# A change to a kernel

A Trainium2 kernel in raw Bass. Each change is traced through the code before it is run; then its result is given, and at the end why.

## The inputs

From the reference program:

~~~python
kernel_name = 'mk_xattn_ffn_d2_seqx_r4_9eacf6'
~~~

The reference program's inputs, by name, type and shape:

~~~text
x: float32 [8, 100, 256]
ctx_768: float32 [8, 361, 192]
mask_BxS2_bf1: bool [8, 361]
L0_xattn_Wq: float32 [256, 256]
L0_xattn_bq: float32 [256]
L0_xattn_Wk: float32 [192, 256]
L0_xattn_bk: float32 [256]
L0_xattn_Wv: float32 [192, 256]
L0_xattn_bv: float32 [256]
L0_xattn_Wo: float32 [256, 256]
L0_xattn_bo: float32 [256]
L0_ffn_Wg: float32 [256, 8]
L0_ffn_bg: float32 [8]
L0_ffn_W1: float32 [8, 256, 1024]
L0_ffn_b1: float32 [8, 1024]
L0_ffn_W2: float32 [8, 1024, 256]
L0_ffn_b2: float32 [8, 256]
L1_xattn_g_norm: float32 [256]
L1_xattn_Wq: float32 [256, 512]
L1_xattn_Wkv: float32 [192, 1024]
L1_xattn_null_kv: float32 [2, 64]
L1_xattn_q_scale: float32 [64]
L1_xattn_k_scale: float32 [64]
L1_xattn_Wo: float32 [512, 256]
L1_xattn_g_out: float32 [256]
L1_ffn_router_w: float32 [64, 256]
L1_ffn_e_bias: float32 [64]
L1_ffn_Wg: float32 [64, 256, 128]
L1_ffn_Wu: float32 [64, 256, 128]
L1_ffn_Wd: float32 [64, 128, 256]
L1_ffn_SWg: float32 [256, 256]
L1_ffn_SWu: float32 [256, 256]
L1_ffn_SWd: float32 [256, 256]
~~~

## The kernel

This version passes the check below. Parts that the changes do not touch are left out, as marked.

~~~python
import numpy as np
import concourse.bass as bass
from concourse import mybir
F32 = mybir.dt.float32
F32R = mybir.dt.float32r
I32 = mybir.dt.int32
U32 = mybir.dt.uint32
U8 = mybir.dt.uint8
ACT = mybir.ActivationFunctionType
ALU = mybir.AluOpType
AX = mybir.AxisListType
P = 128
B, NQ, D = 8, 100, 256
NKV, DC = 361, 192
DCC = DC // 2
DREST = DC - 128
FULL, TAIL = 2, NKV - 2 * P
EPS = 1e-5
# ... lines 19 to 22 left out
NPB = 4
SLOT_V = 3 * 512
def build(nc, a):
    sb = nc.alloc_sbuf_tensor
    sem = nc.alloc_semaphore
    psum = nc.alloc_psum_tensor("psum", [P, 8, 512], F32)
    x = sb("x", [NQ, B + 1, D], F32)
    ident = sb("ident", [P, P], F32)
    ones_row = sb("ones_row", [1, P], F32)
    eps_col = sb("eps_col", [P, 1], F32)
    stats = sb("stats", [NQ, B + 1, 6], F32)
    mv = sb("mv", [NQ, B, 2], F32)
    rstd = sb("rstd", [NQ, B], F32)
    std = sb("std", [NQ, B], F32)
# ... lines 37 to 42 left out
    qm_at = nc.sbuf_base
# ... lines 44 to 54 left out
    o_tok = sb("o_tok", [NQ, 512], F32)
# ... lines 56 to 61 left out
    CTX0 = B + 1
    xn = sb("xn", [NQ, D], F32)
    xnT = sb("xnT", [P, 2, NQ], F32)
# ... lines 65 to 116 left out
    top_weight = sb("top_weight", [NQ, B], F32)
# ... lines 118 to 129 left out
    HD1, SCALE1 = 64, 8.0
    FLT_MAX = float(np.finfo(np.float32).max)
    flat = lambda t: t[:, :, :].rearrange("p a b -> p (a b)")
    two = lambda v: v[:, 0:1024].rearrange("p (c n) -> p c n", c=2)
    wk1, wv1 = (two(vals_arena[:, 6 * SLOT_V + k * 1024:]) for k in range(2))
    wk1_high, wk1_low, wv1_high, wv1_low = (
        two(nc.alloc_sbuf_tensor_at(n, [P, 1024], F32R, offset=qm_at + 4 * 1024 * k)[:, :])
        for k, n in enumerate(("wk1_high", "wk1_low", "wv1_high", "wv1_low")))
    ctxT_full = nc.alloc_sbuf_tensor_at("ctxT_full", [P, 2, NKV], F32, offset=qm_at + 4 * 1024 * 4)
# ... lines 139 to 144 stand in the diff
    ctxT_high, ctxT_low = ([nc.alloc_sbuf_tensor_at(f"ctxT_{n}{p}", [P, 2, NKV], F32R, offset=at[p])
                            for p in range(2)] for n, at in (
        ("high", (ctxT_at, probs_at + 4 * (3 * D + 2 * (NKV + 3)))),
        ("low", (probs_at + 4 * 3 * D, probsT1_at))))
    mask_bias = [flat(ctx_nat[p])[0:NQ, 0:NKV + 1] for p in range(2)]
    wo1 = sb("wo1", [P, 4, D], F32)
    g_norm = sb("g_norm", [NQ, D], F32)
    g_out = sb("g_out", [NQ, D], F32)
    turn = sb("turn", [NQ, NPB], F32)
    pool_turn = sb("pool_turn", [1, 1], F32)
    flt_max = sb("flt_max", [NQ, 1], F32)
    mask_u8 = sb("mask_u8", [NQ, B + 1, NKV], U8)
    null_row = sb("null_row", [P, HD1], F32)
    null_col = sb("null_col", [P, 1], F32)
    null_ss = sb("null_ss", [P, 1], F32)
    q_scale_col = sb("q_scale_col", [P, 1], F32)
    k_scale_col = sb("k_scale_col", [P, 1], F32)
    q1_scale = sb("q1_scale", [P, 1], F32)
    key_ss = sb("key_ss", [P, 3, 8], F32)
    q_ss = sb("q_ss", [NQ, 8], F32)
    row_max = sb("row_max", [NQ, B], F32)
# ... lines 166 to 219 left out
    ln_stats, ln_std = sem("ln_stats"), sem("ln_std")
# ... lines 221 to 223 left out
    ctxT_in_psum, ctxT_ready = sem("ctxT_in_psum"), sem("ctxT_ready")
    xn_ready, xnT_in_psum, xnT_ready = sem("xn_ready"), sem("xnT_in_psum"), sem("xnT_ready")
# ... lines 226 to 244 left out
    y_gathered = [sem(f"y_gathered{p}") for p in range(2)]
    x2_added, x2_step = sem("x2_added"), sem("x2_step")
    w1x_high, w1x_split = sem("w1x_high"), sem("w1x_split")
    ctxT_split = sem("ctxT_split")
# ... lines 249 to 255 left out
    v1_in_psum = sem("v1_in_psum")
    v1_stored = sem("v1_stored")
    q1_in_psum = sem("q1_in_psum")
    k1_squared = sem("k1_squared")
    k1_ss = sem("k1_ss")
    k1_norm = sem("k1_norm")
    k1_inv = sem("k1_inv")
    k1_scaled = sem("k1_scaled")
    q1_squared = sem("q1_squared")
    q1_factor = sem("q1_factor")
    q1_ss = sem("q1_ss")
    q1_norm = sem("q1_norm")
    q1_inv = sem("q1_inv")
    q1_scaled = sem("q1_scaled")
    kT1_stored = sem("kT1_stored")
    kT1_in_psum = sem("kT1_in_psum")
    k1_in_psum = sem("k1_in_psum")
    qT1_stored = sem("qT1_stored")
    qT1_in_psum = sem("qT1_in_psum")
# ... lines 275 to 324 left out
    NK1 = NKV + 1
# ... lines 326 to 343 left out
            s.stats_ready = sem("L1_stats_ready")
    A1 = Attn1()
    ctxT_ps = psum[0:DCC, 0:2, 0:NKV]
    ctxT1_ps = psum[:, 0:2, 0:NKV]
    k_ps = psum[:, 2:4, 0:NKV]
    v_ps = psum[:, 4:6, :].rearrange("p a (t n) -> p (a t) n", t=2)
    xnT_ps = psum[:, 6, 0:2 * NQ].rearrange("p (c n) -> p c n", c=2)
# ... lines 351 to 357 stand in the diff
    o_ps = psum[:, 6, 0:4 * NQ].rearrange("p (g n) -> p g n", g=4)
    y_ps = psum[:, 7, :]
    rows = [P, P, TAIL]
    rows1 = [P, P, TAIL + 1]
    def sp_load0(sp):
        sp.dma_start(x[:, 1:B + 1, :], a["x"].rearrange("b q d -> q b d")).then_inc(x_loaded, 16)
        sp_ctx(sp, 0, 0)
# ... lines 365 to 374 left out
        for dst, src in (
            (wo0[:, :, :], a["L0_xattn_Wo"].rearrange("(c p) n -> p c n", p=P)),
            (bo0_rows, a["L0_xattn_bo"].rearrange("(o n) -> o n", o=1).broadcast_to([NQ, D])),
        ):
            sp.dma_start(dst, src).then_inc(wo0_loaded, 16)
    def sp_ctx(sp, b, p):
# ... lines 381 to 383 left out
        sp.dma_start(ctx_nat[p][0:TAIL, FULL, 0:DC], src[FULL * P:NKV, :]).then_inc(ctx_loaded[p], 16)
    def sp_ctx1(sp, b, p):
        sp_ctx(sp, b, p)
        src = a["ctx_768"][b][:, P:DC]
        sp.dma_start(ctx_nat[p][:, 0:FULL, DC:2 * P], src[0:FULL * P, :].rearrange("(t p) d -> p t d", p=P)
                     ).then_inc(ctx_loaded[p], 16)
        sp.dma_start(ctx_nat[p][0:TAIL, FULL, DC:2 * P], src[FULL * P:NKV, :]).then_inc(ctx_loaded[p], 16)
    def sp_project0(sp):
        with sp.Fori(1, B // 2) as i:
            for p in range(2):
                sp.wait_ge(ctxT_in_psum, 2 * i + p - 1)
                sp_ctx(sp, 2 * i + p, p)
        sp.wait_ge(ctxT_in_psum, B - 1)
        sp.sem_inc(ctx_loaded[0], 32)
    def pool_consts(pool):
        nc.gpsimd.memset(ident[:, :], 0.0).then_inc(consts_ready, 1)
        nc.gpsimd.memset(headmask[:, :], 1.0).then_inc(consts_ready, 1)
        nc.gpsimd.memset(eps_col[:, :], EPS).then_inc(consts_ready, 1)
# ... lines 402 to 422 left out
    def mark(ins):
        dve_steps[0] += 1
        ins.then_inc(dve_step, 1)
    def marked(dve):
        dve.wait_ge(dve_step, dve_steps[0])
    def step(dve, ins):
        mark(ins)
        marked(dve)
    def dve_ln_finish(dve, n_std):
        for b in range(B):
            nc.vector.bn_aggr(mv[:, b, :], stats[:, b + 1, :]).then_inc(ln_stats, 1)
        dve.wait_ge(ln_std, n_std)
        step(dve, nc.vector.reciprocal(rstd[:, :], std[:, :]))
    def act_std(act, k):
        act.wait_ge(ln_stats, B * (k + 1))
        act.wait_ge(consts_ready, N_FIRST)
        nc.scalar.activation(std[:, :], mv[:, :, 1], ACT.Sqrt, bias=eps_col[0:NQ, :]).then_inc(ln_std, 1)
    def dve_project0(dve):
        dve.wait_ge(consts_ready, N_HEADMASK)
        step(dve, nc.vector.tensor_reduce(parity[:, :], headmask[:, :].rearrange("p (i r) -> p r i", r=2), AX.X, ALU.max))
        nc.vector.tensor_scalar(parity[:, :], parity[:, :], SCALE0, None, ALU.mult).then_inc(parity_ready, 1)
# ... lines 444 to 498 left out
    def act_project0(act):
# ... lines 500 to 509 left out
        with act.Fori(0, B // 2) as i:
            for p in range(2):
                b = 2 * i + p
                act.wait_ge(k_in_psum, b + 1)
                for m in range(2):
                    nc.scalar.activation(A0.kT[:, m, bass.ds(b * NKV, NKV)], k_ps[:, m, :], ACT.Identity,
                                         bias=bk0[:, m:m + 1]).then_inc(k_stored, 1)
                take_ctx(b + 1, 1 - p)
                act.wait_ge(q_in_psum, b + 1)
                for m in range(2):
                    for r in range(2):
                        nc.scalar.activation(q0_all[:, r, m, bass.ds(b * NQ, NQ)], q_ps[:, m, :], ACT.Identity,
                                             bias=bq0m[:, r, m:m + 1], scale=parity[:, r:r + 1]).then_inc(q_stored, 1)
# ... lines 523 to 534 left out
    def pe_attend0(pe):
        def scores(m):
            if m > 0:
                pe.wait_ge(A0.clipped, 2 * m)
            b, c, heads = quad0(m)
            for strip, r in heads:
                at = slice(32 * strip, 32 * strip + 32)
# ... lines 542 to 553 left out
        def weighted(m):
            b, c, heads = quad0(m)
# ... lines 556 to 558 left out
            for t in range(3):
                for strip, r in heads:
                    h = head0(c, strip, r)
                    at = 32 * (h % 4)
# ... lines 563 to 600 left out
    def act_attend0(act):
        def exps(n):
            act.wait_ge(A0.clamped, 2 * n + 2)
            for hh in range(2):
                row = probs[:, n % NPB, hh, 0:NKV]
# ... lines 606 to 645 left out
    def dve_attend0(dve):
# ... lines 647 to 657 left out
        def normalise(b):
            dve.wait_ge(A0.tok_ready, b + 1)
            heads = y_ps[0:NQ, :].rearrange("q (h e) -> q h e", e=32)
# ... lines 661 to 665 left out
        def add(b):
# ... lines 667 to 733 left out
    def dve_gate(dve):
# ... lines 735 to 751 left out
        each = back.unsqueeze(1).broadcast_to([NQ, B, E0])
# ... lines 753 to 756 left out
        nc.vector.tensor_tensor(logits[:, :, :], logits[:, :, :], top, ALU.subtract).then_inc(g_centred, 1)
# ... lines 758 to 774 left out
        before = route_a[:, :].rearrange("p (b e k) -> p b e k", b=B, e=E0)
# ... lines 776 to 785 left out
    def act_gate(act):
        act.wait_ge(ln_stats, 2 * B)
        nc.scalar.activation(std[:, B - 1:B], mv[:, B - 1:B, 1], ACT.Sqrt, bias=eps_col[0:NQ, :]).then_inc(ln_std, 1)
        for k in range(B // 2):
            act.wait_ge(xnT_in_psum, B + 2 * k + 2)
            nc.scalar.activation(xnT0[:, :, 2 * k * NQ:2 * (k + 1) * NQ].rearrange("p c (b n) -> p b c n", b=2),
                                 xnT_all_ps[k], ACT.Copy).then_inc(xnT_ready, 2)
        act.wait_ge(g_centred, 1)
        nc.scalar.activation(logits[:, :, :], logits[:, :, :], ACT.Exp).then_inc(g_exp, 1)
    def pe_gate(pe):
        pe.wait_ge(gate_loaded, 32)
        pe.wait_ge(A0.added, B)
        for b in range(B):
            pe.wait_ge(xn_ready, B + b + 1)
# ... lines 800 to 802 left out
            last.then_inc(xnT_in_psum, 1)
        for b in range(B):
            pe.wait_ge(xnT_ready, B + 2 * (b // 2) + 2)
# ... lines 806 to 812 left out
    def pool_dispatch(pool):
        pool.wait_ge(slots_ready, 2)
        pool.wait_ge(xn_ready, 2 * B)
        pool.wait_ge(xs_cleared, 32)
        for b in range(B):
            nc.gpsimd.indirect_dma_start(
                out=xs_dram, out_offset=bass.IndirectOffsetOnAxis(ap=slot[:, b:b + 1], axis=0),
                in_=xn_all[:, b, :], in_offset=None).then_inc(xs_scattered, 16)
    def split_ctx1(pool, n, p):
        pool.wait_ge(ctxT_ready, n)
        nc.gpsimd.tensor_tensor(ctxT_low[p][:, :, :], ctxT_full[:, :, :], ctxT_high[p][:, :, :].bitcast(F32), ALU.subtract
                                ).then_inc(ctxT_split, 1)
    def pool_project1(pool):
        pool.wait_ge(ys_stored, 16 * all_blocks(pool) + 16)
        nc.gpsimd.tensor_tensor(pool_turn[:, :], ones_row[0:1, 0:1], ones_row[0:1, 0:1], ALU.mult)
        def gather(b):
            nc.gpsimd.indirect_dma_start(
                out=y_tok[:, b % 2, :], out_offset=None, in_=ys_dram,
                in_offset=bass.IndirectOffsetOnAxis(ap=slot[:, b:b + 1], axis=0)).then_inc(y_gathered[b % 2], 16)
# ... lines 832 to 838 stand in the diff
    def all_blocks(e):
        return e.value_load(per_expert_i[0:1, 2, E0 - 1:E0], min_val=E0, max_val=NBLK)
    def each_block(e, run):
        def within(n):
            return nc.s_assert_within(n, 0, NBLK - 1, skip_runtime_bounds_check_because=
                                      "all experts take NBLK blocks at most")
        e.wait_ge(slots_ready, 1)
        with e.Fori(0, E0 // 2) as i:
            for p in range(2):
                blocks = e.value_load(per_expert_i[0:1, 0, bass.ds(2 * i + p, 1)], min_val=1, max_val=MAXB)
                first = e.value_load(per_expert_i[0:1, 1, bass.ds(2 * i + p, 1)], min_val=0, max_val=NBLK - 1)
                run(first, i, p, True)
                with e.If(blocks > 1):
                    run(within(first + 1), i, p, False)
                    with e.If(blocks > 2):
                        with e.Fori(2, MAXB) as k:
                            with e.If(blocks > k):
                                run(within(first + k), i, p, False)
    def sp_experts(sp):
# ... lines 858 to 865 left out
        def block(n, i, p, first):
# ... lines 867 to 872 left out
            sp.dma_start(ys_dram[bass.ds(n * P, P), :], ys_rows).then_inc(ys_stored, 16)
# ... lines 874 to 876 left out
    def transpose_ctx1(pe, p, loaded):
        pe.wait_ge(ctx_loaded[p], 32 * (B // 2 + 1 - p) + 2 * loaded)
        for t in range(3):
            cols = slice(t * P, t * P + rows[t])
            nc.tensor.transpose(ctxT1_ps[:, 0, cols], ctx_nat[p][0:rows[t], t, 0:P], ident[0:rows[t], 0:rows[t]])
            last = nc.tensor.transpose(ctxT1_ps[:, 1, cols], ctx_nat[p][0:rows[t], t, P:2 * P], ident[0:rows[t], 0:rows[t]])
        last.then_inc(ctxT_in_psum, 1)
    def pe_experts(pe):
# ... lines 885 to 912 left out
        pe.wait_ge(ctxT_split, 1)
        pe.sem_inc(ys_ready, 1)
        pe.wait_ge(biases_loaded, 32)
        nc.tensor.transpose(b1_ps, b1_rows[:, :], ident[0:E0 * HC, 0:E0 * HC]).then_inc(b1_in_psum, 1)
        take_rows(0)
        each_block(pe, block)
    def take_ctx1(act, n, p, first=False):
        act.wait_ge(ctxT_in_psum, n)
        if not first:
            act.wait_ge(ctxT_split, n - 1 - CTX0)
        nc.scalar.activation(ctxT_full[:, :, :], ctxT1_ps, ACT.Copy)
        nc.scalar.activation(ctxT_high[p][:, :, :], ctxT1_ps, ACT.Copy).then_inc(ctxT_ready, 1)
    def act_experts(act):
        def load_rows(n):
            act.dma_start(xs_rows, xs_dram[bass.ds(n * P, P), :]).then_inc(xs_loaded, 16)
        def block(n, i, p, first):
            if first:
                act.wait_ge(b1_ready, 2 * i + p + 2)
            for half in range(2):
                act.wait_ge(hidden_in_psum, 2 * n + half + 1)
                for m in range(4 * half, 4 * half + 4):
                    last = nc.scalar.activation(hT[:, m, :], hid_ps[half][:, m % 4, :], ACT.Silu,
                                                bias=b1_col[p][:, m:m + 1])
# ... lines 936 to 944 left out
    def dve_experts(dve):
# ... lines 946 to 948 left out
        def block(n, i, p, first):
            take_rows(n + 1)
            if first:
                nc.vector.tensor_copy(b1_col[1 - p], b1_all[:, bass.ds(2 * i + p + 1, 1), :]).then_inc(b1_ready, 1)
            dve.wait_ge(ys_in_psum, n + 1)
            dve.wait_ge(ys_stored, 16 * n + 16)
            nc.vector.tensor_tensor(ys_rows, ys_ps, b2_all[:, bass.ds(2 * i + p, 1), :].rearrange("p e d -> p (e d)"),
                                    ALU.add).then_inc(ys_ready, 1)
# ... lines 957 to 962 left out
        dve.sem_inc(ys_stored, 16)
        take_rows(0)
        each_block(dve, block)
        nc.vector.memset(turn[:, 0:1], 0.0).then_inc(experts_taken, 1)
# ... lines 967 to 986 left out
    def sp_load1_weights(sp):
        sp.wait_ge(A0.added, B)
        for p in range(2):
            sp_ctx1(sp, p, p)
        for w, at in ((wk1, 0), (wv1, 512)):
            src = a["L1_xattn_Wkv"][:, at:at + 512]
            sp.dma_start(w[:, 0, :], src[0:P, :]).then_inc(w1x_loaded, 16)
            for k in range(2):
                sp.dma_start(w[k * DREST:(k + 1) * DREST, 1, :], src[P:DC, :]).then_inc(w1x_loaded, 16)
        sp.dma_start(wq1, a["L1_xattn_Wq"].rearrange("(c p) n -> p c n", p=P)).then_inc(w1x_loaded, 16)
    def sp_project1(sp):
        sp.wait_ge(ys_stored, 16 * all_blocks(sp) + 16)
        sp.wait_ge(w1x_split, 2)
        for h in range(8):
            sp.dma_start(v_all[TAIL:TAIL + 1, :, FULL, h * HD1:(h + 1) * HD1],
                         a["L1_xattn_null_kv"][1:2, :].unsqueeze(1).broadcast_to([1, B, HD1])).then_inc(null_v_stored, 16)
        with sp.Fori(1, B // 2) as i:
# ... lines 1004 to 1011 stand in the diff
        pool.wait_ge(consts_ready, N_CONSTS + N_MOE_CONSTS + 2)
        pool.wait_ge(const1_loaded, 16 * N_CONST1)
        nc.gpsimd.memset(flt_max[:, :], FLT_MAX).then_inc(mask_null, 1)
# ... lines 1015 to 1021 stand in the diff
        nc.scalar.activation(mask_bias[p][:, 0:NKV], mask_u8[:, b, :], ACT.Identity, bias=flt_max[:, 0:1],
                             scale=-FLT_MAX).then_inc(mask_ready, 1)
    def act_split_weights1(act):
        act.wait_ge(w1x_loaded, 16 * 7)
        nc.scalar.activation(wk1_high, wk1, ACT.Copy).then_inc(w1x_high, 1)
        nc.scalar.activation(wv1_high, wv1, ACT.Copy).then_inc(w1x_high, 1)
    def pool_split_weights1(pool):
        for k, (w, high, low) in enumerate(((wk1, wk1_high, wk1_low), (wv1, wv1_high, wv1_low))):
            pool.wait_ge(w1x_high, k + 1)
            nc.gpsimd.tensor_tensor(low, w, high.bitcast(F32), ALU.subtract).then_inc(w1x_split, 1)
    def dve_project1(dve):
        total = all_blocks(dve)
# ... lines 1034 to 1196 stand in the diff
        def scores(n):
            if n >= 2:
                pe.wait_ge(A1.max_ready, n - 1)
            b, s = n // PAIRS1, n % PAIRS1
            for hh in range(2):
                at = slice(HD1 * hh, HD1 * hh + HD1)
                last = nc.tensor.matmul(score_ps[n % 2][0:NQ, hh, 0:NK1], A1.qT[at, s, b * NQ:(b + 1) * NQ],
                                        A1.kT[at, s, b * NK1:(b + 1) * NK1], start=True, stop=True)
            last.then_inc(A1.scores_ready, 1)
        def transposes(n):
            pe.wait_ge(A1.exp_done, n + 1)
            for t in range(3):
                for hh in range(2):
                    last = nc.tensor.transpose(pT_ps[0:rows1[t], t, hh * NQ:(hh + 1) * NQ],
                                               probs[:, n % NPB, hh, t * P:t * P + rows1[t]], ident[0:NQ, 0:NQ])
            last.then_inc(A1.transposed, 1)
        def weighted(n):
# ... lines 1214 to 1217 left out
            for t in range(3):
                for hh in range(2):
                    at = slice(HD1 * hh, HD1 * hh + HD1)
# ... lines 1221 to 1257 left out
    def act_attend1(act):
        def exps(n):
# ... lines 1260 to 1263 left out
            for hh in range(2):
                row = probs[:, n % NPB, hh, 0:NK1]
# ... lines 1266 to 1273 left out
        def finish_take(b):
            act.wait_ge(A1.attended, b + 1)
            nc.scalar.activation(oT[:, :, :], o_ps, ACT.Copy).then_inc(A1.out_taken, 1)
# ... lines 1277 to 1355 left out
    def x_aggregate1(half):
        for b in half:
            nc.vector.bn_aggr(mv[:, b, :], stats[:, b + 1, :]).then_inc(ln_stats, 1)
    def dve_before_last1(dve):
        dve.wait_ge(A1.stats_ready, B - 1)
        for b in range(B - 1):
            nc.vector.bn_aggr(mv[:, b, :], stats[:, b + 1, :]).then_inc(ln_stats, 1)
        dve.wait_ge(ln_stats, 4 * B - 1)
        for b in HALVES[0]:
            centre1(b)
    def dve_while_projecting1(dve):
        for b in range(B // 2, B - 1):
            centre1(b)
        dve.wait_ge(ln_std, N_STD1 + 1)
# ... lines 1370 to 1373 left out
    def act_std_before_last1(act):
        act.wait_ge(ln_stats, 4 * B - 1)
        nc.scalar.activation(std[:, 0:B - 1], mv[:, 0:B - 1, 1], ACT.Sqrt, bias=eps_col[0:NQ, :]).then_inc(ln_std, 1)
    def dve_add1(dve):
        dve.wait_ge(A1.stats_ready, B)
        nc.vector.bn_aggr(mv[:, B - 1, :], stats[:, B, :]).then_inc(ln_stats, 1)
# ... lines 1380 to 1382 left out
        dve.wait_ge(ln_stats, 4 * B)
        centre1(B - 1)
        marked(dve)
        dve.wait_ge(ln_std, N_STD1 + 2)
# ... lines 1387 to 1394 left out
        for k, half in enumerate(HALVES):
            dve.wait_ge(ln_std, N_STD1 + 3 + k)
            cols = slice(half[0], half[-1] + 1)
            step(dve, nc.vector.reciprocal(rstd[:, cols], std[:, cols]))
            for b in half:
                nc.vector.tensor_scalar(z_all[:, b + 1, :], x[:, b + 1, :], mv[:, b, 0:1], rstd[:, b:b + 1], ALU.subtract,
                                        ALU.mult).then_inc(xn_ready, 1)
    def act_add1(act):
        act.wait_ge(ln_stats, 4 * B)
        nc.scalar.activation(std[:, B - 1:B], mv[:, B - 1:B, 1], ACT.Sqrt, bias=eps_col[0:NQ, :]).then_inc(ln_std, 1)
        for k in range(2):
            cols = slice(k * B // 2, (k + 1) * B // 2)
            act.wait_ge(ln_stats, 4 * B + (k + 1) * B // 2)
            nc.scalar.activation(std[:, cols], mv[:, cols, 1], ACT.Sqrt, bias=eps_col[0:NQ, :]).then_inc(ln_std, 1)
    gu_ps = [psum[:, k, 0:HT] for k in range(4)]
    yT_ps = [psum[:, 4 + k, 0:HT] for k in range(4)]
    coefT_ps = [psum[0:E1, 5, 0:5 * NQ], psum[0:E1, 6, 0:(B - 5) * NQ]]
    r_logits_ps = psum[0:NQ, 4, :].rearrange("q (b e) -> q b e", b=B)
    r_wT_ps = psum[:, 6, 0:2 * E1].rearrange("p (c e) -> p c e", c=2)
    r_count_ps = psum[0:E1, 7, 0:1]
    r_before_ps = psum[0:E1, 7, 8:9]
    r_total_ps = psum[0:E1, 7, 16:17]
    r_list_ps = psum[0:1, 7, 64:64 + E1]
    sh_y_ps = [psum[0:NQ, k, :].rearrange("q (b d) -> q b d", b=2) for k in range(4)]
    def pool_consts_ffn1(pool):
        nc.gpsimd.iota(iota64[:, :], [[1, E1]], base=0, channel_multiplier=0, allow_small_or_imprecise_dtypes=True
                       ).then_inc(consts_ready, 1)
        nc.gpsimd.iota(e_col[:, :], [[1, 1]], base=0, channel_multiplier=1, allow_small_or_imprecise_dtypes=True
# ... lines 1423 to 1429 stand in the diff
        for dst, name in ((swg, "SWg"), (swu, "SWu"), (swd, "SWd")):
            sp.dma_start(dst, a["L1_ffn_" + name].rearrange("(c p) n -> p c n", p=P)).then_inc(sh_loaded, 16)
    def sp_experts1(sp):
        def load(i, p):
            n = 2 * i + p
            e = sp.value_load(expert_list[0:1, bass.ds(n, 1)], min_val=0, max_val=E1 - 1)
            sp.wait_ge(we_split, 4 * i + p + 3)
            for at, name in ((0, "Wg"), (2 * H1, "Wu")):
                sp.dma_start(we[p][:, at:at + 2 * H1].rearrange("q (c h) -> q c h", c=2),
                             a["L1_ffn_" + name].rearrange("e (c q) h -> q (e c) h", q=P)[
                                 :, bass.ds(2 * e, 2), :]).then_inc(we_loaded[p], 16)
            sp.dma_start(we[p][:, WGU:WALL], a["L1_ffn_Wd"].rearrange("e q d -> (e q) d")[
                bass.ds(e * H1, H1), :]).then_inc(we_loaded[p], 16)
        def load_coef(i, p):
            e = sp.value_load(expert_list[0:1, bass.ds(2 * i + p, 1)], min_val=0, max_val=E1 - 1)
            sp.wait_ge(coef_used, 4 * i + 2 * p + 2)
            sp.dma_start(coef_rows[p], coefT_dram[bass.ds(e, 1), :].broadcast_to([P, B * NQ])
# ... lines 1447 to 1460 left out
    def pe_gate1(pe):
# ... lines 1462 to 1467 left out
        for b in range(B):
            pe.wait_ge(xn_ready, 3 * B + b + 1)
# ... lines 1470 to 1472 left out
            last.then_inc(xnT_in_psum, 1)
        for b in range(B):
            pe.wait_ge(xnT_ready, 3 * B + 2 * (b // 2) + 2)
# ... lines 1476 to 1479 left out
    def pe_shared(pe):
        pe.wait_ge(sh_loaded, 48)
        pe.wait_ge(xnT_ready, 4 * B)
# ... lines 1483 to 1497 left out
        for b in range(B):
# ... lines 1499 to 1506 left out
            if b == 5:
                pe.wait_ge(route_step, 5)
                for bb in range(B):
                    at = bb % 5 * NQ
                    last = nc.tensor.transpose(coefT_ps[bb // 5][:, at:at + NQ], coef[:, bb, :], ident[0:NQ, 0:NQ])
                last.then_inc(route_sums, 1)
    def act_shared(act):
        act.wait_ge(r_wT_in_psum, 1)
        nc.scalar.activation(routerT, r_wT_ps, ACT.Copy).then_inc(r_wT_ready, 1)
        for k in range(B // 2):
            act.wait_ge(xnT_in_psum, 3 * B + 2 * k + 2)
            nc.scalar.activation(xnT_all[:, :, 2 * k * NQ:2 * (k + 1) * NQ].rearrange("p c (b n) -> p b c n", b=2),
                                 xnT_all_ps[k], ACT.Copy).then_inc(xnT_ready, 2)
        act.wait_ge(xnT_ready, 4 * B)
        nc.scalar.activation(xT_high, xnT_all, ACT.Copy).then_inc(x_high_ready, 1)
# ... lines 1522 to 1534 left out
        for k, cols in enumerate((slice(0, 5 * NQ), slice(5 * NQ, B * NQ))):
# ... lines 1536 to 1548 left out
    def dve_route1(dve):
# ... lines 1550 to 1556 left out
        high, low = grid(0, 4), grid(1, 4)
        nc.vector.tensor_tensor(high, eights[:, :, 0:4], eights[:, :, 4:8], ALU.max)
        step(dve, nc.vector.tensor_tensor(low, eights[:, :, 0:4], eights[:, :, 4:8], ALU.min))
        for n, to in ((2, 2), (1, 0)):
# ... lines 1561 to 1566 left out
            high, low = top, second
# ... lines 1568 to 1607 left out
    def pe_experts1(pe):
# ... lines 1609 to 1616 left out
        def gate_up(i, p):
            n = 2 * i + p
            pe.wait_ge(we_split, 4 * i + p + 1 + 4)
            for half in range(2):
                tok = slice(half * HT, (half + 1) * HT)
                pe.wait_ge(h1_full, 2 * n + half + 1)
                for k in range(2):
                    for c in range(2):
                        col = slice((2 * k + c) * H1, (2 * k + c + 1) * H1)
                        ps = gu_ps[2 * half + k]
# ... lines 1627 to 1630 left out
        def down(i, p):
            n = 2 * i + p
            pe.wait_ge(we_split, 4 * i + 2 + p + 1 + 4)
            for half in range(2):
                pe.wait_ge(h1_ready, 2 * n + half + 1 + 2)
                tok = slice(half * HT, (half + 1) * HT)
                for c in range(2):
                    col = slice(WGU + c * P, WGU + (c + 1) * P)
                    ps = yT_ps[2 * half + c]
# ... lines 1640 to 1730 left out
    def dve_experts1(dve):
# ... lines 1732 to 1743 left out
        for k in range(4):
            dve.wait_ge(sh_y_in_psum, k + 1)
            two = x[:, 2 * k + 1:2 * k + 3, :]
            nc.vector.tensor_tensor(two, two, sh_y_ps[k], ALU.add).then_inc(sh_added, 1)
        dve.wait_ge(sh_added, 4)
        dve.wait_ge(route_step, 4)
        dve.sem_inc(h1_full, 2)
        dve.sem_inc(coef_used, 4)
# ... lines 1752 to 1759 left out
        for k in range(4):
            dve.wait_ge(out_in_psum, k + 1)
            two = x[:, 2 * k + 1:2 * k + 3, :]
            nc.vector.tensor_tensor(two, two, sh_y_ps[k], ALU.add).then_inc(x_final, 1)
    with nc.Block() as block:
# ... lines 1765 to 1820 left out
        def _(pe):
            pe_project0(pe)
            pe.wait_ge(q_stored, 4 * B)
            pe.wait_ge(k_stored, 2 * B)
            pe.wait_ge(v_stored, 2 * B)
            pe.wait_ge(consts_ready, N_CONSTS)
            pe.wait_ge(wo0_loaded, 32)
            pe_attend0(pe)
# ... lines 1829 to 1840 stand in the diff
            pe_experts1(pe)
_INS = ["x", "ctx_768", "mask_BxS2_bf1", "L0_xattn_Wq", "L0_xattn_bq", "L0_xattn_Wk", "L0_xattn_bk", "L0_xattn_Wv",
        "L0_xattn_bv", "L0_xattn_Wo", "L0_xattn_bo", "L0_ffn_Wg", "L0_ffn_bg", "L0_ffn_W1", "L0_ffn_b1", "L0_ffn_W2",
        "L0_ffn_b2", "L1_xattn_g_norm", "L1_xattn_Wq", "L1_xattn_Wkv", "L1_xattn_null_kv", "L1_xattn_q_scale",
        "L1_xattn_k_scale", "L1_xattn_Wo", "L1_xattn_g_out", "L1_ffn_router_w", "L1_ffn_e_bias", "L1_ffn_Wg",
        "L1_ffn_Wu", "L1_ffn_Wd", "L1_ffn_SWg", "L1_ffn_SWu", "L1_ffn_SWd"]
# ... lines 1847 to 1862 left out
~~~

## The check

Each version is built for the chip and then run in the instruction-level simulator with its race detector on. The run must end, and the outputs must be finite and agree with the reference within bounds. A version can fail by a data race, a semaphore race, a deadlock, NaN or inf, wrong values, a read of memory that it has not written, or a refusal by the build. The simulator fills memory that was never written with NaN and refuses most reads of bytes that still belong to an earlier tile. The race detector takes semaphore waits and drains, with what follows from them, as order. Queue order serves between TensorE's matmuls and transposes, except in the row-tile case below; on another engine it does not order a compute instruction's write after an earlier compute instruction's read, whatever the distance. It also counts as data races, when nothing orders them, two engines on one PSUM bank and 32-partition quadrant, reads included; two matmuls from different row tiles of one tiling mode into one bank and quadrant; and two Pool instructions in which different Q7 cores both read or both write the same 16 partitions, the cores being counted from each operand's start partition. A wait on an engine's compute instruction covers its earlier compute instructions. Most reads of SBUF or PSUM bytes last written under another tensor's name are refused, padding included.

## Change 1, to the kernel above

~~~diff
--- before.py
+++ after.py
@@ -139,6 +139,8 @@
     wq1 = two(early[:, :])
     k_tok_full = early[:, 1024:2048].rearrange("p (t n) -> p t n", t=2)
     k_tok = [k_tok_full[:, 0, :], k_tok_full[:, 1, :], flat(probsT[0])[:, 0:512]]
+    k_sq_full = nc.alloc_sbuf_tensor_at("k_sq_full", [P, 2, 512], F32, offset=qm_at + 4 * (1024 * 4 + 2 * (NKV + 3)))[:, :, :]
+    k_sq_tail = sb("k_sq_tail", [P, 512], F32)[:, :]
     probs_row = probs[:, :, :, :].rearrange("q a b n -> q (a b n)")
     y_tok = probs_row[:, 0:2 * D].rearrange("q (p d) -> q p d", p=2)
     y_row = probs_row[:, 2 * D:3 * D]
@@ -351,7 +353,8 @@
     q_ps = psum[:, 7, 0:2 * NQ].rearrange("p (c n) -> p c n", c=2)
     xnT1_ps = psum[:, 7, 0:2 * NQ].rearrange("p (c n) -> p c n", c=2)
     k1_ps = psum[:, 2:5, :]
-    v1_ps = [psum[:, k, :] for k in (5, 6, 5)]
+    v1_ps = [psum[:, k, :] for k in (6, 5, 6)]
+    kT1_ps = [psum[:, k, :] for k in (5, 6, 5)]
     q1_ps = psum[:, 7, :]
     score_ps = [psum[:, 2 * k:2 * k + 2, :] for k in range(2)]
     pT_ps = psum[:, 4:6, :].rearrange("p a (t n) -> p (a t) n", t=2)[:, 0:3, 0:2 * NQ]
@@ -832,7 +835,8 @@
         gather(0)
         gather(1)
         for b in range(B):
-            split_ctx1(pool, CTX0 + b + 2, (b + 1) % 2)
+            if b + 1 < B:
+                split_ctx1(pool, CTX0 + b + 2, (b + 1) % 2)
             if b + 2 < B:
                 pool.wait_ge(x2_added, b + 1)
                 gather(b + 2)
@@ -1004,8 +1008,6 @@
             for p in range(2):
                 sp.wait_ge(ctxT_in_psum, CTX0 + 2 * i + p - 1)
                 sp_ctx1(sp, 2 * i + p, p)
-        sp.wait_ge(ctxT_in_psum, CTX0 + B - 1)
-        sp_ctx1(sp, 0, 0)
     def pool_consts1(pool):
         nc.gpsimd.memset(q1_scale[:, :], -SCALE1).then_inc(consts_ready, 1)
         nc.gpsimd.memset(key_ss[:, :, :], 1.0).then_inc(consts_ready, 1)
@@ -1015,7 +1017,7 @@
         nc.gpsimd.tensor_scalar(q1_scale[:, :], q1_scale[:, :], q_scale_col[:, 0:1], k_scale_col[:, 0:1], ALU.mult,
                                 ALU.mult).then_inc(consts_ready, 1)
     def pool_mask_clear(pool):
-        pool.wait_ge(ctxT_in_psum, CTX0 + B + 1)
+        pool.wait_ge(ctxT_in_psum, CTX0 + B)
         for p in range(2):
             nc.gpsimd.memset(mask_bias[p][:, NKV:NKV + 1], 0.0).then_inc(mask_null, 1)
     def act_mask_bias(act, b, p):
@@ -1034,163 +1036,229 @@
         dve.wait_ge(ys_stored, 16 * total + 16)
         dve.wait_ge(xs_loaded, 16 * total + 32)
         dve.wait_ge(null_norm, 2)
-        mark(nc.vector.tensor_scalar(null_ss[:, :], null_ss[:, :], 1e-12, None, ALU.max))
-        marked(dve)
-        mark(nc.vector.reciprocal(null_ss[:, :], null_ss[:, :]))
-        marked(dve)
-        mark(nc.vector.tensor_tensor(null_col[:, :], null_col[:, :], null_ss[:, :], ALU.mult))
-        marked(dve)
+        step(dve, nc.vector.tensor_scalar(null_ss[:, :], null_ss[:, :], 1e-12, None, ALU.max))
+        step(dve, nc.vector.reciprocal(null_ss[:, :], null_ss[:, :]))
+        step(dve, nc.vector.tensor_tensor(null_col[:, :], null_col[:, :], null_ss[:, :], ALU.mult))
         nc.vector.tensor_copy(
             A1.kT.rearrange("p c (b n) -> p c b n", n=NK1)[:, :, :, NKV],
             null_col[:, :].unsqueeze(2).broadcast_to([P, 4, B])).then_inc(null_k_stored, 1)
         dve.wait_ge(const1_loaded, 16 * N_CONST1)
-        def invert(ss, norm, b, ready):
+        heads = lambda v: v.rearrange("p (h e) -> p h e", e=HD1)
+        mean = mv[:, 0, 0:1]
+        def normalised_x(b):
+            row = x[:, b + 1, :]
+            dve.wait_ge(y_gathered[b % 2], 16 * (b // 2) + 16)
+            nc.vector.scalar_tensor_tensor(row, y_tok[:, b % 2, :], top_weight[:, b:b + 1], row, ALU.mult, ALU.add
+                                           ).then_inc(x2_added, 1)
+            dve.wait_ge(x2_added, b + 1)
+            nc.vector.bn_stats(stats[:, 0, :], row).then_inc(x2_step, 1)
+            nc.vector.tensor_reduce(row_max[:, 0:1], row, AX.X, ALU.max).then_inc(x2_step, 1)
+            dve.wait_ge(x2_step, X2_STEPS * b + 1)
+            nc.vector.bn_aggr(mv[:, 0, :], stats[:, 0, :]).then_inc(x2_step, 1)
+            dve.wait_ge(x2_step, X2_STEPS * b + 3)
+            nc.vector.tensor_scalar(row_max[:, 0:1], row_max[:, 0:1], mean, None, ALU.subtract).then_inc(x2_step, 1)
+            dve.wait_ge(xnT_in_psum, 2 * B + b)
+            nc.vector.scalar_tensor_tensor(xn[:, :], row, mean, g_norm[:, :], ALU.subtract, ALU.mult
+                                           ).then_inc(xn_ready, 1)
+            dve.wait_ge(x2_step, X2_STEPS * b + 4)
+            nc.vector.tensor_tensor(row_max[:, 0:1], row_max[:, 0:1], row_max[:, 0:1], ALU.mult).then_inc(ln_stats, 1)
+        def x_factor(b):
+            dve.wait_ge(ln_std, 3 + b + 1)
+            nc.vector.reciprocal(rstd[:, 0:1], std[:, 0:1]).then_inc(q1_factor, 1)
+        def invert(ss, norm, b, ready, each):
             dve.wait_ge(norm, b + 1)
             nc.vector.tensor_scalar(ss, ss, 1e-12, None, ALU.max).then_inc(ready, 1)
-            dve.wait_ge(ready, 2 * b + 1)
+            dve.wait_ge(ready, each * b + 1)
             nc.vector.reciprocal(ss, ss).then_inc(ready, 1)
-            dve.wait_ge(ready, 2 * b + 2)
-        heads = lambda v: v.rearrange("p (h e) -> p h e", e=HD1)
-        with dve.Fori(0, B // 2) as i:
-            for p in range(2):
-                b = 2 * i + p
-                count = [0]
-                def chain(ins, wait=True):
-                    count[0] += 1
-                    ins.then_inc(x2_step, 1)
-                    if wait:
-                        dve.wait_ge(x2_step, X2_STEPS * b + count[0])
-                mean = mv[:, 0, 0:1]
-                dve.wait_ge(y_gathered[p], 16 * i + 16)
-                chain(nc.vector.scalar_tensor_tensor(y_row, y_tok[:, p, :], top_weight[:, bass.ds(b, 1)], x[:, b + 1, :],
-                                                     ALU.mult, ALU.add))
-                chain(nc.vector.tensor_reduce(row_max[:, 0:1], y_row, AX.X, ALU.max), wait=False)
-                chain(nc.vector.bn_stats(stats[:, 0, :], y_row), wait=False)
-                nc.vector.tensor_copy(x[:, b + 1, :], y_row).then_inc(x2_added, 1)
-                dve.wait_ge(x2_step, X2_STEPS * b + count[0])
-                chain(nc.vector.memset(turn[:, 0:1], 0.0), wait=False)
-                chain(nc.vector.bn_aggr(mv[:, 0, :], stats[:, 0, :]))
-                dve.wait_ge(xnT_in_psum, 2 * B + b)
-                nc.vector.scalar_tensor_tensor(xn[:, :], y_row, mean, g_norm[:, :], ALU.subtract, ALU.mult
-                                               ).then_inc(xn_ready, 1)
-                chain(nc.vector.tensor_scalar(row_max[:, 0:1], row_max[:, 0:1], mean, None, ALU.subtract))
-                nc.vector.tensor_tensor(row_max[:, 0:1], row_max[:, 0:1], row_max[:, 0:1], ALU.mult).then_inc(ln_stats, 1)
-                dve.wait_ge(xnT_in_psum, 2 * B + b + 1)
-                nc.vector.tensor_copy(xnT[:, :, :], xnT1_ps).then_inc(xnT_ready, 1)
-                dve.wait_ge(ln_std, 3 + b + 1)
-                nc.vector.reciprocal(rstd[:, 0:1], std[:, 0:1]).then_inc(q1_factor, 1)
-                dve.wait_ge(k1_squared, 2 * b + 1)
-                nc.vector.tensor_reduce(key_ss[:, 0:FULL, :], k_tok_full.rearrange("p t (h e) -> p t h e", e=HD1),
-                                        AX.X, ALU.add).then_inc(k1_ss, 1)
-                dve.wait_ge(k1_squared, 2 * b + 2)
-                nc.vector.tensor_reduce(key_ss[0:TAIL, FULL, :], heads(k_tok[FULL][0:TAIL, :]), AX.X, ALU.add
-                                        ).then_inc(k1_ss, 1)
-                invert(key_ss[:, :, :], k1_norm, b, k1_inv)
-                each = key_ss[:, :, :].unsqueeze(3).broadcast_to([P, 3, 8, HD1])
-                for t in range(3):
-                    nc.vector.tensor_tensor(heads(k_tok[t][0:rows[t], :]), heads(k1_ps[0:rows[t], t, :]),
-                                            each[0:rows[t], t], ALU.mult).then_inc(k1_scaled, 1)
-                dve.wait_ge(q1_squared, b + 1)
-                nc.vector.tensor_reduce(q_ss[:, :], heads(o_tok[:, :]), AX.X, ALU.add).then_inc(q1_ss, 1)
-                invert(q_ss[:, :], q1_norm, b, q1_inv)
-                chain(nc.vector.tensor_scalar(q_ss[:, :], q_ss[:, :], rstd[:, 0:1], None, ALU.mult))
-                nc.vector.tensor_tensor(heads(o_tok[:, :]), heads(q1_ps[0:NQ, :]),
-                                        q_ss[:, :].unsqueeze(2).broadcast_to([NQ, 8, HD1]), ALU.mult
-                                        ).then_inc(q1_scaled, 1)
-    X2_STEPS = 7
+            dve.wait_ge(ready, each * b + 2)
+        def scale_keys(b):
+            dve.wait_ge(k1_squared, 2 * b + 1)
+            nc.vector.tensor_reduce(key_ss[:, 0:FULL, :], k_sq_full.rearrange("p t (h e) -> p t h e", e=HD1),
+                                    AX.X, ALU.add).then_inc(k1_ss, 1)
+            dve.wait_ge(k1_squared, 2 * b + 2)
+            nc.vector.tensor_reduce(key_ss[0:TAIL, FULL, :], heads(k_sq_tail[0:TAIL, :]), AX.X, ALU.add
+                                    ).then_inc(k1_ss, 1)
+            invert(key_ss[:, :, :], k1_norm, b, k1_inv, 2)
+            each = key_ss[:, :, :].unsqueeze(3).broadcast_to([P, 3, 8, HD1])
+            for t in range(3):
+                if b > 0:
+                    dve.wait_ge(kT1_in_psum, 3 * (b - 1) + t + 1)
+                nc.vector.tensor_tensor(heads(k_tok[t][0:rows[t], :]), heads(k1_ps[0:rows[t], t, :]),
+                                        each[0:rows[t], t], ALU.mult).then_inc(k1_scaled, 1)
+        def scale_queries(b):
+            dve.wait_ge(q1_squared, b + 1)
+            nc.vector.tensor_reduce(q_ss[:, :], heads(o_tok[:, :]), AX.X, ALU.add).then_inc(q1_ss, 1)
+            invert(q_ss[:, :], q1_norm, b, q1_inv, 3)
+            nc.vector.tensor_scalar(q_ss[:, :], q_ss[:, :], rstd[:, 0:1], None, ALU.mult).then_inc(q1_inv, 1)
+            dve.wait_ge(q1_inv, 3 * b + 3)
+            nc.vector.tensor_tensor(heads(o_tok[:, :]), heads(q1_ps[0:NQ, :]),
+                                    q_ss[:, :].unsqueeze(2).broadcast_to([NQ, 8, HD1]), ALU.mult
+                                    ).then_inc(q1_scaled, 1)
+        normalised_x(0)
+        for b in range(B):
+            scale_keys(b)
+            if b == 0:
+                x_factor(0)
+            dve.wait_ge(xnT_in_psum, 2 * B + b + 1)
+            nc.vector.tensor_copy(xnT[:, :, :], xnT1_ps).then_inc(xnT_ready, 1)
+            if b + 1 < B:
+                normalised_x(b + 1)
+            scale_queries(b)
+            if b + 1 < B:
+                x_factor(b + 1)
+    X2_STEPS = 4
     def pe_project1(pe):
         def first_rows(p, ps, t, high, low):
             cols = slice(t * P, t * P + rows[t])
             nc.tensor.matmul(ps, ctxT_high[p][:, 0, cols], high[:, 0, :], start=True, stop=False)
             nc.tensor.matmul(ps, ctxT_high[p][:, 0, cols], low[:, 0, :], start=False, stop=False)
             nc.tensor.matmul(ps, ctxT_low[p][:, 0, cols], high[:, 0, :], start=False, stop=False)
-        def rest_rows(p, tiles, high, low):
-            for x_part, w_part in ((ctxT_high[p], high), (ctxT_high[p], low), (ctxT_low[p], high)):
-                for k, (ps, t) in enumerate(tiles):
-                    at = slice(k * DREST, (k + 1) * DREST)
-                    last = nc.tensor.matmul(ps, x_part[at, 1, t * P:t * P + rows[t]], w_part[at, 1, :],
-                                            start=False, stop=(x_part is ctxT_low[p]))
+            nc.tensor.matmul(ps, ctxT_high[p][:, 1, cols], low[:, 1, :], start=False, stop=False)
+        def rest_rows(p, tiles, high):
+            for k, (ps, t) in enumerate(tiles):
+                at = slice(k * DREST, (k + 1) * DREST)
+                last = nc.tensor.matmul(ps, ctxT_low[p][at, 1, t * P:t * P + rows[t]], high[at, 1, :],
+                                        start=False, stop=True)
             return last
-        pe.wait_ge(w1x_split, 2)
-        with pe.Fori(0, B // 2) as i:
-            for p in range(2):
-                b = 2 * i + p
-                pe.wait_ge(ctxT_split, b + 1)
-                keys = [(k1_ps[0:rows[t], t, :], t) for t in range(3)]
-                for ps, t in keys:
-                    pe.wait_ge(kT1_stored, 3 * b + t + 1)
-                    first_rows(p, ps, t, wk1_high, wk1_low)
-                    if t == 1:
-                        rest_rows(p, keys[0:2], wk1_high, wk1_low)
-                rest_rows(p, keys[2:3], wk1_high, wk1_low).then_inc(k1_in_psum, 1)
+        def keys(b):
+            tiles = [(k1_ps[0:rows[t], t, :], t) for t in range(3)]
+            for ps, t in tiles:
+                if b > 0:
+                    pe.wait_ge(k1_scaled, 3 * (b - 1) + t + 1)
+                first_rows(b % 2, ps, t, wk1_high, wk1_low)
+                if t == 1:
+                    rest_rows(b % 2, tiles[0:2], wk1_high).then_inc(k1_in_psum, 1)
+            rest_rows(b % 2, tiles[2:3], wk1_high).then_inc(k1_in_psum, 1)
+        def key_transposes(b, t):
+            pe.wait_ge(k1_scaled, 3 * b + t + 1)
+            if t < FULL:
+                pe.wait_ge(v1_stored, 3 * b + t + 2)
+            else:
+                pe.wait_ge(kT1_stored, 3 * b + 1)
+            for c in range(4):
+                last = nc.tensor.transpose(kT1_ps[t][:, c * P:c * P + rows[t]],
+                                           k_tok[t][0:rows[t], c * P:(c + 1) * P], ident[0:rows[t], 0:rows[t]])
+            last.then_inc(kT1_in_psum, 1)
+        def query_transposes(b):
+            pe.wait_ge(q1_scaled, b + 1)
+            for c in range(4):
+                last = nc.tensor.transpose(q1_ps[:, c * NQ:(c + 1) * NQ], o_tok[:, c * P:(c + 1) * P],
+                                           ident[0:NQ, 0:NQ])
+            last.then_inc(qT1_in_psum, 1)
+        def x_transposes(b):
+            pe.wait_ge(xn_ready, 2 * B + b + 1)
+            if b > 0:
+                pe.wait_ge(qT1_stored, b)
+            for c in range(2):
+                last = nc.tensor.transpose(xnT1_ps[:, c, :], xn[:, c * P:(c + 1) * P], ident[0:NQ, 0:NQ])
+            last.then_inc(xnT_in_psum, 1)
+        def queries(b):
+            pe.wait_ge(xnT_ready, 2 * B + b + 1)
+            for c in range(2):
+                last = nc.tensor.matmul(q1_ps[0:NQ, :], xnT[:, c, :], wq1[:, c, :], start=(c == 0), stop=(c == 1))
+            last.then_inc(q1_in_psum, 1)
+        def values(b, part):
+            tiles = [(v1_ps[t][0:rows[t], :], t) for t in range(3)]
+            if part == 0:
+                for k in range(FULL):
+                    if b > 0:
+                        pe.wait_ge(kT1_stored, 3 * (b - 1) + 2 + k)
+                    first_rows(b % 2, *tiles[k], wv1_high, wv1_low)
+            elif part == 1:
+                rest_rows(b % 2, tiles[0:2], wv1_high).then_inc(v1_in_psum, 2)
+            else:
+                pe.wait_ge(v1_stored, 3 * b + 1)
+                first_rows(b % 2, *tiles[2], wv1_high, wv1_low)
+                rest_rows(b % 2, tiles[2:3], wv1_high).then_inc(v1_in_psum, 1)
+        pe.wait_ge(w1x_split, 4)
+        for b in range(B):
+            pe.wait_ge(ctxT_split, b + 1)
+            keys(b)
+            if b == 0:
                 pe.wait_ge(experts_taken, 1)
-                transpose_ctx1(pe, 1 - p, 32 * i + 32 * (p + 1))
-                values = [(v1_ps[t][0:rows[t], :], t) for t in range(3)]
-                first_rows(p, *values[0], wv1_high, wv1_low)
-                pe.wait_ge(xn_ready, 2 * B + b + 1)
-                pe.wait_ge(qT1_stored, b + 1)
-                for c in range(2):
-                    last = nc.tensor.transpose(xnT1_ps[:, c, :], xn[:, c * P:(c + 1) * P], ident[0:NQ, 0:NQ])
-                last.then_inc(xnT_in_psum, 1)
-                pe.wait_ge(xnT_ready, 2 * B + b + 1)
-                for c in range(2):
-                    last = nc.tensor.matmul(q1_ps[0:NQ, :], xnT[:, c, :], wq1[:, c, :], start=(c == 0), stop=(c == 1))
-                last.then_inc(q1_in_psum, 1)
-                first_rows(p, *values[1], wv1_high, wv1_low)
-                rest_rows(p, values[0:2], wv1_high, wv1_low).then_inc(v1_in_psum, 2)
-                pe.wait_ge(v1_stored, 3 * b + 1)
-                first_rows(p, *values[2], wv1_high, wv1_low)
-                rest_rows(p, values[2:3], wv1_high, wv1_low).then_inc(v1_in_psum, 1)
-                for t in range(3):
-                    pe.wait_ge(k1_scaled, 3 * b + t + 1)
-                    for c in range(4):
-                        last = nc.tensor.transpose(k1_ps[:, t, c * P:c * P + rows[t]],
-                                                   k_tok[t][0:rows[t], c * P:(c + 1) * P], ident[0:rows[t], 0:rows[t]])
-                    last.then_inc(kT1_in_psum, 1)
-                pe.wait_ge(q1_scaled, b + 1)
-                for c in range(4):
-                    last = nc.tensor.transpose(q1_ps[:, c * NQ:(c + 1) * NQ], o_tok[:, c * P:(c + 1) * P],
-                                               ident[0:NQ, 0:NQ])
-                last.then_inc(qT1_in_psum, 1)
+                transpose_ctx1(pe, 1, 32)
+                values(0, 0)
+                values(0, 1)
+                values(0, 2)
+                x_transposes(0)
+                queries(0)
+                continue
+            key_transposes(b - 1, 0)
+            key_transposes(b - 1, 1)
+            query_transposes(b - 1)
+            if b + 1 < B:
+                transpose_ctx1(pe, (b + 1) % 2, 32 * ((b + 1) // 2) + (32 if b % 2 == 0 else 0))
+            key_transposes(b - 1, 2)
+            values(b, 0)
+            x_transposes(b)
+            values(b, 1)
+            queries(b)
+            values(b, 2)
+        key_transposes(B - 1, 0)
+        key_transposes(B - 1, 1)
+        query_transposes(B - 1)
+        key_transposes(B - 1, 2)
     def act_project1(act):
         def keep_v(b, t):
             act.wait_ge(v1_in_psum, 3 * b + t + 1)
             nc.scalar.activation(v_all[0:rows[t], b, t, :], v1_ps[t][0:rows[t], :], ACT.Copy).then_inc(v1_stored, 1)
+        def keep_keys(b, t):
+            act.wait_ge(kT1_in_psum, 3 * b + t + 1)
+            nc.scalar.activation(A1.kT[:, :, b * NK1 + t * P:b * NK1 + t * P + rows[t]],
+                                 kT1_ps[t].rearrange("p (c n) -> p c n", c=4)[:, :, 0:rows[t]], ACT.Copy
+                                 ).then_inc(kT1_stored, 1)
+        def keep_queries(b):
+            act.wait_ge(qT1_in_psum, b + 1)
+            nc.scalar.activation(A1.qT[:, :, b * NQ:(b + 1) * NQ],
+                                 q1_ps[:, 0:4 * NQ].rearrange("p (c n) -> p c n", c=4), ACT.Copy,
+                                 scale=q1_scale[:, 0:1]).then_inc(qT1_stored, 1)
+        def x_std(b):
+            act.wait_ge(ln_stats, 2 * B + b + 1)
+            nc.scalar.activation(std[:, 0:1], row_max[:, 0:1], ACT.Sqrt, bias=mv[:, 0, 1:2], scale=EPS).then_inc(ln_std, 1)
+        for k, (w, low) in enumerate(((wk1, wk1_low), (wv1, wv1_low))):
+            act.wait_ge(w1x_split, 2)
+            nc.scalar.activation(low[DREST:P, 1, :], w[DREST:P, 1, :], ACT.Copy).then_inc(w1x_split, 1)
         act.wait_ge(const1_loaded, 16 * N_CONST1)
         act.wait_ge(consts_ready, N_CONSTS + N_MOE_CONSTS + 3)
-        act.sem_inc(kT1_stored, 3)
-        act.sem_inc(qT1_stored, 1)
         nc.scalar.activation(null_row[:, :], null_row[:, :], ACT.Square, accum_out=null_ss[:, :]).then_inc(null_norm, 1)
         act.wait_ge(null_norm, 1)
         nc.scalar.activation(null_ss[:, :], null_ss[:, :], ACT.Sqrt).then_inc(null_norm, 1)
-        with act.Fori(0, B // 2) as i:
-            for p in range(2):
-                b = 2 * i + p
-                act.wait_ge(ln_stats, 2 * B + b + 1)
-                nc.scalar.activation(std[:, 0:1], row_max[:, 0:1], ACT.Sqrt, bias=mv[:, 0, 1:2], scale=EPS).then_inc(ln_std, 1)
-                act.wait_ge(k1_in_psum, b + 1)
-                nc.scalar.activation(k_tok_full, k1_ps[:, 0:FULL, :], ACT.Square).then_inc(k1_squared, 1)
-                nc.scalar.activation(k_tok[FULL][0:TAIL, :], k1_ps[0:TAIL, FULL, :], ACT.Square).then_inc(k1_squared, 1)
-                take_ctx1(act, CTX0 + b + 2, 1 - p)
-                keep_v(b, 0)
-                act.wait_ge(k1_ss, 2 * b + 2)
-                nc.scalar.activation(key_ss[:, :, :], key_ss[:, :, :], ACT.Sqrt).then_inc(k1_norm, 1)
-                act.wait_ge(q1_in_psum, b + 1)
-                act.wait_ge(q1_factor, b + 1)
-                nc.scalar.activation(o_tok[:, :], q1_ps[0:NQ, :], ACT.Square, scale=rstd[:, 0:1]).then_inc(q1_squared, 1)
-                keep_v(b, 1)
-                act.wait_ge(q1_ss, b + 1)
-                nc.scalar.activation(q_ss[:, :], q_ss[:, :], ACT.Sqrt).then_inc(q1_norm, 1)
+        for b in range(B):
+            act.wait_ge(k1_in_psum, 2 * b + 1)
+            if b > 0:
+                act.wait_ge(k1_ss, 2 * b)
+            nc.scalar.activation(k_sq_full, k1_ps[:, 0:FULL, :], ACT.Square).then_inc(k1_squared, 1)
+            act.wait_ge(k1_in_psum, 2 * b + 2)
+            nc.scalar.activation(k_sq_tail[0:TAIL, :], k1_ps[0:TAIL, FULL, :], ACT.Square).then_inc(k1_squared, 1)
+            if b > 0:
+                keep_keys(b - 1, 0)
+                keep_keys(b - 1, 1)
+            act.wait_ge(k1_ss, 2 * b + 2)
+            nc.scalar.activation(key_ss[:, :, :], key_ss[:, :, :], ACT.Sqrt).then_inc(k1_norm, 1)
+            if b > 0:
+                keep_queries(b - 1)
+                keep_keys(b - 1, 2)
+            if b + 1 < B:
+                take_ctx1(act, CTX0 + b + 2, (b + 1) % 2)
+            if b == 0:
+                x_std(0)
+            keep_v(b, 0)
+            keep_v(b, 1)
+            if b == 0:
                 keep_v(b, 2)
-                for t in range(3):
-                    act.wait_ge(kT1_in_psum, 3 * b + t + 1)
-                    nc.scalar.activation(A1.kT[:, :, bass.ds(b * NK1 + t * P, rows[t])],
-                                         k1_ps[:, t, :].rearrange("p (c n) -> p c n", c=4)[:, :, 0:rows[t]], ACT.Copy
-                                         ).then_inc(kT1_stored, 1)
-                act.wait_ge(qT1_in_psum, b + 1)
-                nc.scalar.activation(A1.qT[:, :, bass.ds(b * NQ, NQ)],
-                                     q1_ps[:, 0:4 * NQ].rearrange("p (c n) -> p c n", c=4), ACT.Copy,
-                                     scale=q1_scale[:, 0:1]).then_inc(qT1_stored, 1)
+            act.wait_ge(q1_in_psum, b + 1)
+            act.wait_ge(q1_factor, b + 1)
+            nc.scalar.activation(o_tok[:, :], q1_ps[0:NQ, :], ACT.Square, scale=rstd[:, 0:1]).then_inc(q1_squared, 1)
+            if b + 1 < B:
+                x_std(b + 1)
+            act.wait_ge(q1_ss, b + 1)
+            nc.scalar.activation(q_ss[:, :], q_ss[:, :], ACT.Sqrt).then_inc(q1_norm, 1)
+            if b > 0:
+                keep_v(b, 2)
+        keep_keys(B - 1, 0)
+        keep_keys(B - 1, 1)
+        keep_queries(B - 1)
+        keep_keys(B - 1, 2)
     PAIRS1 = 4
     N1 = B * PAIRS1
     def pe_attend1(pe):
@@ -1423,7 +1491,7 @@
                        ).then_inc(consts_ready, 1)
     def sp_load_ffn1(sp):
         sp.wait_ge(v1_stored, 3 * B)
-        sp.wait_ge(ctxT_split, B + 1)
+        sp.wait_ge(ctxT_split, B)
         sp.dma_start(router_rows, a["L1_ffn_router_w"]).then_inc(router_loaded, 16)
         sp.dma_start(e_bias[:, :], a["L1_ffn_e_bias"].rearrange("(o e) -> o e", o=1).broadcast_to([NQ, E1])
                      ).then_inc(router_loaded, 16)
@@ -1829,12 +1897,11 @@
             pe_gate(pe)
             pe_experts(pe)
             pe_project1(pe)
-            pe.wait_ge(qT1_stored, B + 1)
-            pe.wait_ge(kT1_stored, 3 * B + 3)
+            pe.wait_ge(qT1_stored, B)
+            pe.wait_ge(kT1_stored, 3 * B)
             pe.wait_ge(v1_stored, 3 * B)
             pe.wait_ge(null_k_stored, 1)
             pe.wait_ge(null_v_stored, 16 * 8)
-            pe.wait_ge(ctxT_split, B + 1)
             pe_attend1(pe)
             pe_gate1(pe)
             pe_shared(pe)
~~~

### Trace

1. The hunks in order.
 - New `k_sq_full` (placed above `ctxT_full`) and `k_sq_tail` (2 KiB).
 - `v1_ps` becomes banks 6, 5, 6; new `kT1_ps` is 5, 6, 5.
 - Pool drops the ninth split; SP drops the repeated load of context 0; the mask wait falls to `CTX0 + B`.
 - `dve_project1`, `pe_project1` and `act_project1` are unrolled and reordered. Semaphores `k1_*`, `q1_*`, `v1_*`, `kT1_*`, `x2_step`, `w1x_split` and the context waits are renumbered. ACT writes the upper half of chunk 1 of the low weights.
 - `sp_load_ffn1` and the PE block lower their final waits.

2. `k_sq_full` begins at float 4096 + 728 = 4824 from `qm_at`, and `ctxT_full` ends at 4096 + 722 = 4818, so these two do not meet. ACT writes it and DVE reads it under the same name. The other tenants of that region are in left-out lines. `k_sq_tail` is small growth; the total cannot be formed.

3. Does the new product keep all terms? In chunk 1, `sp_load1_weights` puts the 64 rest rows in both halves, and `ctx_nat` columns 192:256 repeat 128:192. `low[DREST:P, 1, :]` becomes a rounded copy of w, so the 128-row matmul of `ctxT_high` with `low` gives high·low plus high·w(high). `rest_rows` adds low·high. All three terms are present.

4. Is the ACT write of low ordered? Pool brings `w1x_split` to 2, ACT waits for 2 and makes it 3 and 4, and PE waits for 4. SP waits for 2, which only Pool can supply, since both ACT increments follow that count. Chunk 1 of `wk1` is arena floats 9728:10240, of `wv1` 10752:11264. If `v_all` has the 1536-float slots that `SLOT_V` gives, SP's null row for b=6 lies at 10240:10752 and for b=7 at 11776:12288, outside both reads.

5. Banks 5 and 6. `key_transposes(b-1, 0)` into bank 5 waits `v1_stored` 3(b-1)+2, value tile 1. Tile 1 into bank 6 waits 3(b-1)+3, value tile 2. Tile 2 into bank 5 waits `kT1_stored` 3(b-1)+1. `values(b, 0)` waits 3(b-1)+2 for bank 6 and +3 for bank 5. At b=1 these are 2, 3, 1, 2, 3; at b=7 they are 20, 21, 19, 20, 21. Each names the last reader. The paired row tiles in `rest_rows` go to different banks (2 and 3, or 6 and 5), as the Trainium skill's PSUM page requires.

6. Bank 2-4 reuse: `keys(b)` waits `k1_scaled` 3(b-1)+t+1 for each tile, and the scale follows ACT's square through `k1_squared`. ACT squares banks 2 and 3 at `k1_in_psum` 2b+1 while PE may write bank 4. No shared bank.

7. Could the queues block? At b=0 PE does keys, the context transpose, values, then `x_transposes(0)`. ACT squares, takes the root, takes context 1, does `x_std(0)` and keeps three values; DVE reaches `x_factor(0)` after `scale_keys(0)`, then copies xnT. At b=1, keys wait for `k1_scaled`, which exists, and `keep_keys(0, 0)` follows its transpose. `query_transposes(0)` waits on `scale_queries(0)`, whose normalised row for b=1 needs only `xnT_in_psum` 17. No cycle appears in a middle or last trip.

8. DVE state: `bn_aggr` for b+1 overwrites `mv` after `x_factor(b)` waited on ACT's `ln_std`. `x_factor(b+1)` overwrites `rstd` after `q1_inv` 3b+3 and `q1_squared`. `k_tok` is rewritten only after `kT1_in_psum`. `o_tok` is squared anew after `q1_in_psum` b+1, later in PE order than its transposes. Closed by those waits.

9. `ctxT_high` of parity (b+1)%2 is overwritten at `ctxT_in_psum` CTX0+b+2, whose transpose follows `values(b-1, 2)` in PE order. `ctxT_full` has its `ctxT_split` wait. Splits total 1+7 = 8, matching `B` in the lowered waits.

10. The count on the context load. `transpose_ctx1` waits `ctx_loaded[p]` for `32 * (B // 2 + 1 - p) + 2 * loaded`. Layer 0 leaves 4·32 + 32 = 160 on parity 0 and 128 on parity 1, the bases. Each `sp_ctx1` adds four DMAs of 16, i.e. 64, so `loaded` must be 32 per load of that parity. Context 0 brings parity 0 to 224, context 2 to 288, context 4 to 352, context 6 to 416.

11. The new argument is `32 * ((b + 1) // 2) + (32 if b % 2 == 0 else 0)`.
 - b=0, context 1: 32, wait 192, correct for parity 1.
 - b=1, context 2: 32+0, wait 160+64 = 224. Its load is complete only at 288.
 - b=2, context 3: 64, wait 256, correct.
 - b=3, context 4: 64, wait 288, needed 352.
 - b=5, context 6: 96, wait 352, needed 416.
 The replaced code passed `32 * i + 32 * (p + 1)`, which is 64 for context 2 and 96 for context 4. The base and the load counts did not change.

12. Does another wait order the load of context 2 before PE reads it? SP issues `sp_ctx1(sp, 2, 0)` after `ctxT_in_psum` CTX0+1, the transpose of context 0. At b=1 PE has waited on `ctxT_split` 2, `k1_scaled`, `v1_stored` and `q1_scaled`. None depends on that DMA's completion; they concern contexts 0 and 1. The Trainium skill's DMA page says data has landed only once the full increment has arrived. So the four DMA writes into `ctx_nat[0]` and the PE transposes reading it have no order between them. Even if the DMA happens to finish early, the missing order remains.

13. Weighing: the under-count recurs on every even context from 2 on, and is certain from printed lines. Stale or mixed context values are only a possible consequence; the detector should meet the unordered DMA write and PE read first. It is not chiefly a semaphore race: 224 was reached by context 0's load. The hidden SBUF layout remains a lesser risk. The forecast is a data race on `ctx_nat[0]`.

Verdict before the run: it fails with a data race (chance of passing: 4 in 100).

### Result

The version failed with a data race.

~~~text
RaceCondition: Single-core race (core 0)
READ(ctx_nat0) without proper synchronization with prior op WRITE(ctx_nat0) that updates ctx_loaded0 to 240, but this READ only waited on ctx_loaded0 >= 224. The prior op is SDMA packets on HWDGE queue of SP (qSPDynamicHW) engines 0,1,2,3,4,5,6,7,8,9,10,11,12,13,14,15 (#93 on engine 0).
Prior Instruction I-415 :  SP DMACopy out=[dt.float32@ctx_nat0_set:[[768, 128], [256, 2], [1, 192]], R64[SP_bcreg0_lo:SP_bcreg0_hi]] in=[dt.float32@in_ctx_768_dram_set:R[SP_tmp_413][[192, 128], [24576, 2], [1, 192]], R64[SP_bcreg0_lo:SP_bcreg0_hi]] queue=qSPDynamicHW mode=Copy oob_is_err=True cce_op=AluOpType.bypass single_packet=False ant_dge_precooked=True  update:S[ctx_loaded0]+=16
Current Instruction I-6053 :  PE Matmult wait:S[ctx_loaded0]>=224 out=[dt.float32@psum_set:[[4096, 128], [1, 128]]] in=[dt.float32@ident_set:[[128, 128], [1, 128]], dt.float32@ctx_nat0_set:[[768, 128], [1, 128]]] start_tensor_calc=True stop_tensor_calc=True is_transpose=True tile_size=(128, 128) tile_position=(0, 0) 
~~~

## Trying a fix

Step 11 found this fault. The reported `ctx_loaded0` >= 224 is its wait for context 2; the write reaching 240 is the first DMA of that load, 224 plus 16. The repair must make `loaded` 32 times the loads of that parity, covering contexts 4 and 6 too.

~~~diff
--- before.py
+++ after.py
@@ -1188,5 +1188,5 @@
             query_transposes(b - 1)
             if b + 1 < B:
-                transpose_ctx1(pe, (b + 1) % 2, 32 * ((b + 1) // 2) + (32 if b % 2 == 0 else 0))
+                transpose_ctx1(pe, (b + 1) % 2, 32 * ((b + 1) // 2 + 1))
             key_transposes(b - 1, 2)
             values(b, 0)
~~~

Contexts 2, 4 and 6 now wait for 288, 352 and 416, the full loads; contexts 3, 5 and 7 keep 256, 320 and 384. SP issues each load after the transpose two contexts earlier, so the larger counts are reachable without a cycle. No space is added. The main risk is a fault hidden by the early stop: `k_sq_full` shares a region whose other tenants are left out, and the values were never compared. The printed waits otherwise close. Chance of passing: 80 in 100.

The patched version passed the check.

The pass confirms the threshold repair and shows no second fault; the patched version was not run on a chip. The patch cures the fault: PE waits for the full load it reads, with no more order than needed. It gives up only a transpose that could start before its data had landed; the unrolled order, new banks and reduced rest-row product stay. The forecast's risk around `k_sq_full`, resting on left-out lines, did not appear.

## Why change 1 failed

The deciding rule is from the Trainium skill's DMA page: the data has landed only once the full increment has arrived. Before the change, `32 * i + 32 * (p + 1)` counted every load of the parity, the awaited one included, so the even contexts were protected as well as the odd. On a chip PE could, with the change, transpose stale or mixed context rows (not run).

The trace in hindsight. The forecast was right; steps 10 to 12 decided it.

One false detail, without effect on the verdict: step 7 says the row for b=1 "needs only `xnT_in_psum` 17", but `normalised_x(1)` also waits for `y_gathered[1]` at 16 and for `x2_added` and `x2_step`.

Step 4 assumed the slot layout of `v_all`, and step 2 left the other tenants around `k_sq_full` open, both for left-out lines. The patched version keeps these lines, and the check found no fault there. Step 13 named the hidden layout as a risk only, not as a second fault.

To carry over. When an unrolled loop recomputes a semaphore threshold for a double-buffered load, tabulate the count after each load of that parity against the wait for every trip, even and odd, and compare with the expression it replaces.
